# A change to a kernel

A Trainium2 kernel in Tile. Each change is traced through the code before it is run; then its result is given, and at the end why.

## The inputs

From the reference program:

~~~python
kernel_name = 'mk_seq_preln_d1_jaxref_r2_91e817'
def setup_inputs(seed: int=0):
    np.random.seed(seed)
    _w = jnp.asarray
    def _L0_attn_setup():
        import jax, jax.numpy as jnp
        import numpy as np
        import math
        PHI = (1 + math.sqrt(5)) / 2
        TABLE_SIZE = 2048
        TWO_PI = 2.0 * math.pi
        _ang = np.arange(TABLE_SIZE, dtype=np.float32) * (TWO_PI / TABLE_SIZE)
        SIN_T = jnp.asarray(np.sin(_ang))
        COS_T = jnp.asarray(np.cos(_ang))
        def lookup_sin_cos(theta):
            pos = theta / TWO_PI % 1.0 * TABLE_SIZE
            i0f = jnp.floor(pos)
            frac = pos - i0f
            i0 = i0f.astype(jnp.int32) % TABLE_SIZE
            i1 = (i0 + 1) % TABLE_SIZE
            s = SIN_T[i0] * (1.0 - frac) + SIN_T[i1] * frac
            c = COS_T[i0] * (1.0 - frac) + COS_T[i1] * frac
            return (s, c)
        key = jax.random.key(seed)
        ks = jax.random.split(key, 8)
        B, S, D, H = (2, 1024, 512, 16)
        dh = D // H
        return {'x': jax.random.normal(ks[0], (B, S, D), dtype=jnp.float32), 'w_q': jax.random.normal(ks[1], (H, dh), dtype=jnp.float32) * 0.02, 'b_q': jnp.zeros((H, dh), jnp.float32), 'phi_q': jnp.full((H, dh), PHI, jnp.float32), 'w_k': jax.random.normal(ks[2], (H, dh), dtype=jnp.float32) * 0.02, 'b_k': jnp.zeros((H, dh), jnp.float32), 'phi_k': jnp.full((H, dh), PHI, jnp.float32), 'w_v': jax.random.normal(ks[3], (H, dh), dtype=jnp.float32) * 0.02, 'b_v': jnp.zeros((H, dh), jnp.float32), 'w_out': jax.random.normal(ks[4], (D,), dtype=jnp.float32) * 0.02, 'b_out': jnp.zeros((D,), jnp.float32)}
    _L0_attn_in = _L0_attn_setup()
    def _L0_ffn_setup():
        import jax, jax.numpy as jnp
        import numpy as np
        E = 8
        K = 2
        CAPACITY_FACTOR = 1.25
        key = jax.random.key(seed)
        ks = jax.random.split(key, 4)
        B, T, C, H = (8, 1024, 512, 2048)
        x = jax.random.normal(ks[0], (B, T, C), jnp.float32)
        Wr = jax.random.normal(ks[1], (C, E), jnp.float32) * 0.02
        br = jnp.zeros((E,), jnp.float32)
        W1 = jax.random.normal(ks[2], (E, C, H), jnp.float32) * 0.02
        b1 = jnp.zeros((E, H), jnp.float32)
        W2 = jax.random.normal(ks[3], (E, H, C), jnp.float32) * 0.02
        b2 = jnp.zeros((E, C), jnp.float32)
        return {'x': x, 'Wr': Wr, 'br': br, 'W1': W1, 'b1': b1, 'W2': W2, 'b2': b2}
    _L0_ffn_in = _L0_ffn_setup()
    _d = {'L0_attn_x': _L0_attn_in['x'], 'L0_attn_w_q': _L0_attn_in['w_q'], 'L0_attn_b_q': _L0_attn_in['b_q'], 'L0_attn_phi_q': _L0_attn_in['phi_q'], 'L0_attn_w_k': _L0_attn_in['w_k'], 'L0_attn_b_k': _L0_attn_in['b_k'], 'L0_attn_phi_k': _L0_attn_in['phi_k'], 'L0_attn_w_v': _L0_attn_in['w_v'], 'L0_attn_b_v': _L0_attn_in['b_v'], 'L0_attn_w_out': _L0_attn_in['w_out'], 'L0_attn_b_out': _L0_attn_in['b_out'], 'L0_ffn_Wr': _L0_ffn_in['Wr'], 'L0_ffn_br': _L0_ffn_in['br'], 'L0_ffn_W1': _L0_ffn_in['W1'], 'L0_ffn_b1': _L0_ffn_in['b1'], 'L0_ffn_W2': _L0_ffn_in['W2'], 'L0_ffn_b2': _L0_ffn_in['b2']}
    _x0 = _d['L0_attn_x']
    _d['L0_attn_x'] = jax.random.normal(jax.random.fold_in(jax.random.key(seed), 1), (8, 1024, 512), dtype=_x0.dtype)
    del _x0
    return _d
~~~

## The kernel

This version passes the check below.

~~~python
import math
from contextlib import ExitStack
import numpy as np
import concourse.bass as bass
import concourse.tile as tile
from concourse import mybir
from concourse.masks import make_identity
from concourse._compat import with_exitstack
F32 = mybir.dt.float32
I32 = mybir.dt.int32
BF16 = mybir.dt.bfloat16
AF = mybir.ActivationFunctionType
ALU = mybir.AluOpType
AX = mybir.AxisListType
PSUM = bass.MemoryType.PSUM
DRAM = bass.MemoryType.DRAM
P = 128
B, S, D = 8, 1024, 512
H, DH = 16, 32
NT = B * S
NTT = S // P
NCH = D // P
HPC = P // DH
E, HID, TOPK = 8, 2048, 2
CAP = int(S / E * 1.25)
SLOTS = B * CAP
JR = SLOTS // P
NSLOT = E * SLOTS
NHC = HID // P
EPS = 1e-5
TABLE = 2048
STEP = 2.0 * math.pi / TABLE
PER_RAD = TABLE / (2.0 * math.pi)
STEP_ACT = float(np.nextafter(np.float32(STEP), np.float32(0)))
COS_HALF = math.cos(STEP / 2)
LIFT = 2.0 / (2.0 * math.tan(STEP / 2)) ** 2
UNIT = COS_HALF / LIFT
SUM_SHIFT = TABLE / 8
SUM_UNIT = math.sqrt(2.0) * UNIT
ROUNDT = 1.5 * 2.0**23 * TABLE
SPLIT = 1.5 * 2.0**15
SPLIT_MASK = 0x470000FF
SPLIT_BASE = 2.0**15
FUTURE = -1.0e15
@with_exitstack
def preln_attn_moe_kernel(
    ctx: ExitStack,
    tc: tile.TileContext,
    x,
    w_q,
    b_q,
    phi_q,
    w_k,
    b_k,
    phi_k,
    w_v,
    b_v,
    w_out,
    b_out,
    Wr,
    br,
    W1,
    b1,
    W2,
    b2,
    out,
):
    nc = tc.nc
    const = ctx.enter_context(tc.tile_pool(name="const", bufs=1))
    dram = ctx.enter_context(tc.tile_pool(name="dram", bufs=1, space=DRAM))
    xn2_d = dram.tile([NT + P, D], F32, name="xn2_d")
    slot_d = dram.tile([NSLOT + S * TOPK, 2], I32, name="slot_d")
    base_d = dram.tile([NCH, P, 2, S], F32, name="base_d")
    ident = const.tile([P, P], F32, name="ident")
    make_identity(nc, ident)
    quarter_c = const.tile([P, 1], F32, name="quarter_c")
    nc.vector.memset(quarter_c, math.pi / 2)
    split_c = const.tile([P, 1], F32, name="split_c")
    nc.vector.memset(split_c, -(SPLIT_BASE + 0.5))
    ident_b = const.tile([P, P], BF16, name="ident_b")
    nc.vector.tensor_copy(ident_b, ident)
    neg_half = const.tile([P, NTT], F32, name="neg_half")
    nc.vector.memset(neg_half, -0.5)
    ones = const.tile([P, P], F32, name="ones")
    nc.vector.memset(ones, 1.0)
    before = const.tile([P, P], F32, name="before")
    nc.gpsimd.affine_select(
        out=before,
        in_=ones,
        compare_op=ALU.is_gt,
        fill=0.0,
        base=0,
        pattern=[[1, P]],
        channel_multiplier=-1,
    )
    future = const.tile([P, P], BF16, name="future")
    nc.vector.memset(future, 0.0)
    nc.gpsimd.affine_select(
        out=future,
        in_=future,
        compare_op=ALU.is_ge,
        fill=FUTURE,
        base=0,
        pattern=[[1, P]],
        channel_multiplier=-1,
    )
    time_row = const.tile([P, S], F32, name="time_row")
    nc.gpsimd.iota(
        time_row, pattern=[[1, S]], base=0, channel_multiplier=0,
        allow_small_or_imprecise_dtypes=True,
    )
    e_row = const.tile([P, E], F32, name="e_row")
    nc.gpsimd.iota(
        e_row, pattern=[[1, E]], base=0, channel_multiplier=0,
        allow_small_or_imprecise_dtypes=True,
    )
    e_row_low = const.tile([P, E], F32, name="e_row_low")
    nc.vector.tensor_scalar(e_row_low, e_row, float(E), None, ALU.subtract)
    dropped = const.tile([P, NTT, TOPK], F32, name="dropped")
    nc.gpsimd.iota(
        dropped, pattern=[[P * TOPK, NTT], [1, TOPK]], base=NSLOT, channel_multiplier=TOPK,
        allow_small_or_imprecise_dtypes=True,
    )
    wr_sb = const.tile([P, NCH, E], F32, name="wr_sb")
    nc.sync.dma_start(wr_sb, Wr.rearrange("(c p) e -> p c e", p=P))
    br_b = const.tile([P, E], F32, name="br_b")
    nc.sync.dma_start(br_b, br.partition_broadcast(P))
    b1_t = const.tile([P, E * NHC], F32, name="b1_t")
    vecs = const.tile([P, 6 * NCH], F32, name="vecs")
    inv_qk = const.tile([P, 2 * NCH], F32, name="inv_qk")
    def magnitude(t):
        nc.vector.scalar_tensor_tensor(t, t, -1.0, t, ALU.mult, ALU.max)
        nc.vector.tensor_scalar(t, t, 1.0, None, ALU.add)
        nc.vector.reciprocal(t, t)
    def wrap(t, spare):
        nc.vector.tensor_scalar(spare, t, ROUNDT, ROUNDT, ALU.add, ALU.subtract)
        nc.vector.tensor_tensor(t, t, spare, ALU.subtract)
    inv_v = const.tile([P, D], F32, name="inv_v")
    nc.sync.dma_start(inv_v, w_v.rearrange("h d -> (h d)").partition_broadcast(P))
    bias_v = const.tile([P, D], F32, name="bias_v")
    nc.sync.dma_start(bias_v, b_v.rearrange("h d -> (h d)").partition_broadcast(P))
    bias_o = const.tile([P, D], F32, name="bias_o")
    nc.sync.dma_start(bias_o, b_out.partition_broadcast(P))
    inv_o = const.tile([P, H // 2], F32, name="inv_o")
    nc.vector.memset(inv_o, 0.0)
    for a in range(2):
        nc.sync.dma_start(
            inv_o[a * 64 : a * 64 + DH, :],
            w_out.rearrange("(q a d) -> a d q", a=2, d=DH)[a],
        )
    magnitude(inv_o)
    with tc.tile_pool(name="setup", bufs=1) as setup, tc.tile_pool(
        name="setup_ps", bufs=1, space=PSUM
    ) as setup_ps:
        vec_in = setup.tile([6 * NCH, P], F32, name="vec_in")
        for i, v in enumerate((w_q, w_k, b_q, b_k, phi_q, phi_k)):
            nc.sync.dma_start(
                vec_in[i * NCH : (i + 1) * NCH, :], v.rearrange("(c h) d -> c (h d)", h=HPC)
            )
        b1_in = setup.tile([E * NHC, P], F32, name="b1_in")
        nc.sync.dma_start(b1_in, b1.rearrange("e (c p) -> (e c) p", p=P))
        ps = setup_ps.tile([P, 6 * NCH], F32, name="ps_vec")
        nc.tensor.transpose(ps, vec_in, ident[: 6 * NCH, : 6 * NCH])
        nc.vector.tensor_copy(vecs, ps)
        ps = setup_ps.tile([P, P], F32, name="ps_b1")
        nc.tensor.transpose(ps, b1_in, ident)
        nc.vector.tensor_copy(b1_t, ps)
        wqk = vecs[:, : 2 * NCH]
        nc.vector.tensor_copy(inv_qk, wqk)
        magnitude(inv_qk)
        nc.vector.tensor_scalar(inv_qk, inv_qk, PER_RAD, None, ALU.mult)
        spare = setup.tile([P, D], F32, name="spare")
        magnitude(inv_v)
        nc.vector.tensor_scalar(inv_v, inv_v, PER_RAD, None, ALU.mult)
        for t in (bias_v, bias_o):
            nc.vector.tensor_scalar(t, t, PER_RAD, SUM_SHIFT, ALU.mult, ALU.add)
            wrap(t, spare)
        zero = setup.tile([P, D], F32, name="zero")
        nc.vector.memset(zero, 0.0)
        nc.sync.dma_start(out[NT:, :], zero)
        nc.sync.dma_start(xn2_d[NT:, :], zero)
        empty = setup.tile([P, E, JR, 2], I32, name="empty")
        nc.vector.memset(empty, 0)
        nc.gpsimd.iota(
            empty[:, :, :, 0], pattern=[[0, E], [0, JR]], base=NT, channel_multiplier=1
        )
        nc.sync.dma_start(
            slot_d[:NSLOT, :].rearrange("(e p j) c -> p e (j c)", e=E, p=P),
            empty.rearrange("p e j c -> p e (j c)"),
        )
    with ExitStack() as actx:
        actx.enter_context(
            tc.manual_schedule(engines={mybir.EngineType.Activation, mybir.EngineType.PE})
        )
        pool = lambda name, bufs, **kw: actx.enter_context(tc.tile_pool(name=name, bufs=bufs, **kw))
        xp = pool("xp", 2)
        xnp = pool("xnp", 1)
        qkt = pool("qkt", 1)
        trig = pool("trig", 2)
        qkp = pool("qkp", 3)
        vp = pool("vp", 1)
        ep = pool("ep", 1)
        avp = pool("avp", 2)
        small = pool("small", 2)
        row2 = pool("row2", 2)
        ps_sc = pool("ps_sc", 2, space=PSUM)
        ps_av = pool("ps_av", 2, space=PSUM)
        ps_tr = pool("ps_tr", 2, space=PSUM)
        v_tiles = []
        for i in range(2):
            vt = vp.tile([P, NTT, HPC, 2 * DH], F32, name=f"v_{i}", tag=f"v_{i}")
            nc.vector.memset(vt[:, :, :, DH:], 0.0)
            nc.vector.memset(vt[:, :, :, DH : DH + 1], 1.0 / (SUM_UNIT * PER_RAD))
            v_tiles.append(vt)
        def layernorm_stats(xt):
            mv = small.tile([P, NTT, nc.vector.BN_AGGR_DIM], F32, name="mv")
            for t in range(NTT):
                st = small.tile([P, nc.vector.BN_STATS_DIM], F32, name="st")
                nc.vector.bn_stats(st, xt[:, t, :])
                nc.vector.bn_aggr(mv[:, t, :], st)
            rstd = small.tile([P, NTT], F32, name="rstd")
            nc.vector.tensor_scalar(rstd, mv[:, :, 1], EPS, None, ALU.add)
            nc.gpsimd.tensor_tensor(rstd, rstd, neg_half, ALU.pow)
            return mv, rstd
        x_tiles, xn_tiles = {}, {}
        def load_x(b):
            xt = xp.tile([P, NTT, D], F32, name="x_sb")
            src = x[b].rearrange("(t p) d -> p t d", p=P)
            for h in range(2):
                nc.sync.dma_start(xt[:, 4 * h : 4 * h + 4, :], src[:, 4 * h : 4 * h + 4, :])
            x_tiles[b] = xt
        def layernorm1(b):
            xt = x_tiles[b]
            mv, rstd = layernorm_stats(xt)
            xn = xnp.tile([P, NTT, D], F32, name="xn")
            for t in range(NTT):
                nc.vector.tensor_scalar(
                    xn[:, t, :], xt[:, t, :], mv[:, t, 0:1], rstd[:, t : t + 1],
                    ALU.subtract, ALU.mult,
                )
            xn_tiles[b] = xn
        def split(p, f, r):
            nc.vector.tensor_scalar(r, p, ROUNDT, ROUNDT, ALU.add, ALU.subtract)
            nc.vector.tensor_tensor(r, p, r, ALU.subtract)
            nc.vector.tensor_scalar(f, p, SPLIT, None, ALU.add)
            fi = f.bitcast(I32)
            nc.vector.tensor_scalar(fi, fi, SPLIT_MASK, None, ALU.bitwise_and)
        def square(f):
            nc.scalar.activation(f, f, AF.Square, bias=split_c)
        def sine(r):
            nc.scalar.activation(r, r, AF.Sin, scale=STEP_ACT)
        def times(out, f, s):
            nc.vector.scalar_tensor_tensor(out, f, LIFT, s, ALU.add, ALU.mult)
        def qk_pre(n):
            b, c = divmod(n, NCH)
            xn = xn_tiles[b]
            p = qkt.tile([P, 2, S], F32, name="qk_p")
            f = qkt.tile([P, 2, S], F32, name="qk_f")
            r = qkt.tile([P, 2, S], F32, name="qk_r")
            if b == 0:
                for i in range(2):
                    phi = vecs[:, (4 + i) * NCH + c : (4 + i) * NCH + c + 1]
                    bias = vecs[:, (2 + i) * NCH + c : (2 + i) * NCH + c + 1]
                    nc.vector.tensor_scalar(p[:, i, :], time_row, phi, bias, ALU.mult, ALU.add)
                nc.vector.tensor_scalar(p, p, PER_RAD, None, ALU.mult)
                wrap(p, r)
                nc.sync.dma_start(base_d[c], p)
            else:
                nc.sync.dma_start(p, base_d[c])
            for h in range(2):
                ps = ps_tr.tile([P, 4, P], F32, name="ps_t")
                for t in range(4):
                    nc.tensor.transpose(ps[:, t, :], xn[:, 4 * h + t, c * P : (c + 1) * P], ident)
                for i in range(2):
                    cols = p[:, i, 512 * h : 512 * (h + 1)]
                    nc.vector.scalar_tensor_tensor(
                        cols, ps.rearrange("p t q -> p (t q)"),
                        inv_qk[:, i * NCH + c : i * NCH + c + 1], cols, ALU.mult, ALU.add,
                    )
            split(p, f, r)
            return p, f, r
        def qk_abs(st):
            p, f, r = st
            square(f)
            nc.scalar.activation(p, r, AF.Abs)
        def qk_sin(st):
            p, f, r = st
            nc.scalar.activation(p, p, AF.Sin, bias=quarter_c, scale=-STEP_ACT)
            sine(r)
        def qk_post(st):
            c, f, s = st
            times(c, f, c)
            times(s, f, s)
            pairs = []
            for pr in range(2):
                t = qkp.tile([P, 2, S], F32, name="qk")
                for a in range(2):
                    src = slice((2 * pr + a) * DH, (2 * pr + a + 1) * DH)
                    nc.sync.dma_start(t[a * 64 : a * 64 + DH, :, :], c[src, :, :])
                    nc.sync.dma_start(t[a * 64 + DH : a * 64 + 2 * DH, :, :], s[src, :, :])
                pairs.append(t)
            return pairs
        def by_token(t):
            return t.rearrange("p (t f) -> p t f", f=P)
        def along(row, c):
            return row[:, c * P : (c + 1) * P].unsqueeze(1).to_broadcast([P, NTT, P])
        def v_pre(n):
            b, c = divmod(n, NCH)
            p = trig.tile([P, S], F32, name="v_p", bufs=1)
            f = trig.tile([P, S], F32, name="t_f")
            r = trig.tile([P, S], F32, name="t_r")
            p3 = by_token(p)
            nc.vector.tensor_tensor(
                p3, xn_tiles[b][:, :, c * P : (c + 1) * P], along(inv_v, c), ALU.mult
            )
            nc.vector.tensor_tensor(p3, p3, along(bias_v, c), ALU.add)
            split(p, f, r)
            return f, r
        def v_post(n, st):
            heads = lambda t: t.rearrange("p (t a d) -> p t a d", a=HPC, d=DH)
            times(v_tiles[n % 2][:, :, :, :DH], heads(st[0]), heads(st[1]))
        def o_pre(n, p):
            c = n % NCH
            f = trig.tile([P, S], F32, name="t_f")
            r = trig.tile([P, S], F32, name="t_r")
            p3 = by_token(p)
            nc.vector.tensor_tensor(p3, p3, along(bias_o, c), ALU.add)
            split(p, f, r)
            return f, r
        def o_post(n, st):
            f, s = st
            b, ch = divmod(n, NCH)
            times(s, f, s)
            xs = x_tiles[b][:, :, ch * P : (ch + 1) * P]
            nc.vector.scalar_tensor_tensor(xs, by_token(s), SUM_UNIT, xs, ALU.mult, ALU.add)
        def blocks(h):
            return [
                (max(512 * h, kb * P), min(512, 512 * (h + 1) - kb * P)) for kb in range(4 * h + 4)
            ]
        def scores(pair, h):
            es = []
            for kb, (q0, w) in enumerate(blocks(h)):
                ps = ps_sc.tile([P, 2, 512], F32, name="ps_s")
                own = kb >= 4 * h
                for a in range(2):
                    r = slice(a * 64, (a + 1) * 64)
                    nc.tensor.matmul(
                        ps[:, a, :w], lhsT=pair[r, 1, kb * P : (kb + 1) * P],
                        rhs=pair[r, 0, q0 : q0 + w], start=True, stop=not own,
                    )
                if own:
                    for a in range(2):
                        nc.tensor.matmul(
                            ps[:, a, :P], lhsT=ident_b, rhs=future, start=False, stop=True
                        )
                e = ep.tile([P, 2, w], F32, name=f"e_{w}", bufs=6 if w == 512 else 2)
                nc.scalar.activation(
                    e, ps[:, :, :w], AF.Exp, scale=UNIT * UNIT / math.sqrt(2 * DH)
                )
                es.append(e)
                yield es
        def attend(n, pr, h, es):
            vt = v_tiles[n % 2]
            av = ps_av.tile([P, 512], F32, name="av")
            for kb, (q0, w) in enumerate(blocks(h)):
                if kb:
                    yield
                for a in range(2):
                    nc.tensor.matmul(
                        av[a * 64 : (a + 1) * 64, q0 - 512 * h :], lhsT=vt[:, kb, 2 * pr + a, :],
                        rhs=es[kb][:, a, :], start=(kb == 0), stop=(kb == 4 * h + 3),
                    )
            av_sb = avp.tile([P, 512], F32, name="av_sb")
            q = 2 * (n % NCH) + pr
            nc.vector.tensor_scalar(av_sb, av, inv_o[:, q : q + 1], None, ALU.mult)
            yield av_sb
        def run(*gens):
            last, live = [None] * len(gens), list(range(len(gens)))
            while live:
                for i in list(live):
                    try:
                        got = next(gens[i])
                        last[i] = got if got is not None else last[i]
                    except StopIteration:
                        live.remove(i)
            return last
        def turn(pr, h, av_sb, p):
            ps = ps_tr.tile([P, 4, P], F32, name="ps_t")
            for t in range(4):
                nc.tensor.transpose(ps[:, t, :], av_sb[:, t * P : (t + 1) * P], ident)
            av = ps.rearrange("p t (a f) -> p t a f", a=2)
            rec = small.tile([P, 4, 2, 1], F32, name="rec")
            nc.vector.reciprocal(rec, av[:, :, :, DH : DH + 1])
            dst = p.rearrange("p (t a d) -> p t a d", a=HPC, d=DH)
            nc.vector.tensor_tensor(
                dst[:, 4 * h : 4 * h + 4, 2 * pr : 2 * pr + 2, :], av[:, :, :, :DH],
                rec.to_broadcast([P, 4, 2, DH]), ALU.mult,
            )
        scatters = []
        def scatter_some(k):
            for _ in range(min(k, len(scatters))):
                idx, src = scatters.pop(0)
                nc.gpsimd.indirect_dma_start(
                    out=slot_d, out_offset=bass.IndirectOffsetOnAxis(ap=idx, axis=0),
                    in_=src, in_offset=None,
                )
        def router(b):
            xt = x_tiles[b]
            nc.sync.dma_start(
                out[b * S : (b + 1) * S, :].rearrange("(t p) d -> p t d", p=P), xt
            )
            mv, rstd = layernorm_stats(xt)
            prob = small.tile([P, NTT, E], F32, name="prob")
            TT = nc.vector.tensor_tensor
            STT = nc.vector.scalar_tensor_tensor
            def logits(t, xT):
                lg = ps_tr.tile([P, E], F32, name="ps_t")
                for c in range(NCH):
                    nc.tensor.matmul(
                        lg, lhsT=xT[:, c, :], rhs=wr_sb[:, c, :],
                        start=(c == 0), stop=(c == NCH - 1),
                    )
                TT(prob[:, t, :], lg, br_b, ALU.add)
            before_ = None
            for t in range(NTT):
                xn = row2.tile([P, D], F32, name="xn2")
                nc.vector.tensor_scalar(
                    xn, xt[:, t, :], mv[:, t, 0:1], rstd[:, t : t + 1], ALU.subtract, ALU.mult
                )
                r0 = b * S + t * P
                nc.sync.dma_start(xn2_d[r0 : r0 + P, :], xn)
                ps = ps_tr.tile([P, NCH, P], F32, name="ps_t")
                for c in range(NCH):
                    nc.tensor.transpose(ps[:, c, :], xn[:, c * P : (c + 1) * P], ident)
                xT = row2.tile([P, NCH, P], F32, name="xT")
                nc.scalar.copy(xT, ps)
                if before_ is not None:
                    logits(*before_)
                before_ = (t, xT)
                yield
            logits(*before_)
            yield
            def t3(name):
                return small.tile([P, NTT, E], F32, name=name)
            def t2(name):
                return small.tile([P, NTT], F32, name=name)
            def each(t):
                return t.unsqueeze(2).to_broadcast([P, NTT, E])
            def every(t):
                return t.unsqueeze(1).to_broadcast([P, NTT, E])
            top, tmp = t2("top"), t3("tmp")
            nc.vector.tensor_reduce(top, prob, AX.X, ALU.max)
            TT(prob, prob, each(top), ALU.subtract)
            nc.scalar.activation(prob, prob, AF.Exp)
            nc.vector.tensor_reduce(top, prob, AX.X, ALU.add)
            nc.vector.reciprocal(top, top)
            TT(prob, prob, each(top), ALU.mult)
            gate = small.tile([P, NTT, TOPK], F32, name="gate")
            exp_id = small.tile([P, NTT, TOPK], F32, name="exp_id")
            hot = []
            for k in range(TOPK):
                nc.vector.tensor_reduce(gate[:, :, k], prob, AX.X, ALU.max)
                TT(tmp, prob, each(gate[:, :, k]), ALU.is_equal)
                STT(tmp, tmp, -float(E), every(e_row), ALU.mult, ALU.add)
                nc.vector.tensor_reduce(exp_id[:, :, k], tmp, AX.X, ALU.min)
                oh = t3(f"hot_{k}")
                TT(oh, every(e_row_low), each(exp_id[:, :, k]), ALU.is_equal)
                if k + 1 < TOPK:
                    STT(prob, oh, -2.0, prob, ALU.mult, ALU.add)
                hot.append(oh)
            mask, prior = t3("mask"), t3("prior")
            TT(mask, hot[0], hot[1], ALU.add)
            nc.vector.memset(prior[:, 0, :], 0.0)
            for t in range(1, NTT):
                TT(prior[:, t, :], prior[:, t - 1, :], mask[:, t - 1, :], ALU.add)
            yield
            yield
            place = ps_tr.tile([P, NTT, E], F32, name="ps_t")
            flat = lambda t: t.rearrange("p t e -> p (t e)")
            nc.tensor.matmul(flat(place), lhsT=before, rhs=flat(mask), start=True, stop=False)
            nc.tensor.matmul(flat(place), lhsT=ones, rhs=flat(prior), start=False, stop=True)
            spot = small.tile([P, NTT, TOPK], F32, name="spot")
            for k in range(TOPK):
                TT(tmp, hot[k], place, ALU.mult)
                nc.vector.tensor_reduce(spot[:, :, k], tmp, AX.X, ALU.add)
            keep = small.tile([P, NTT, TOPK], F32, name="keep")
            nc.vector.tensor_scalar(keep, spot, float(CAP), None, ALU.is_lt)
            STT(spot, exp_id, float(SLOTS), spot, ALU.mult, ALU.add)
            STT(spot, spot, float(E * SLOTS + b * CAP), dropped, ALU.add, ALU.subtract)
            TT(spot, spot, keep, ALU.mult)
            TT(spot, spot, dropped, ALU.add)
            slot = small.tile([P, NTT, TOPK], I32, name="slot")
            nc.vector.tensor_copy(slot, spot)
            meta = small.tile([P, NTT, TOPK, 2], I32, name="meta")
            nc.gpsimd.iota(
                meta[:, :, :, 0], pattern=[[P, NTT], [0, TOPK]], base=b * S, channel_multiplier=1
            )
            nc.vector.tensor_copy(meta[:, :, :, 1].bitcast(F32), gate)
            for t in range(NTT):
                for k in range(TOPK):
                    scatters.append((slot[:, t, k : k + 1], meta[:, t, k, :]))
            yield
        NCK = B * NCH
        idle = iter(())
        load_x(0)
        layernorm1(0)
        load_x(1)
        qk_st, v_st = qk_pre(0), v_pre(0)
        qk_abs(qk_st)
        qk_sin(qk_st)
        sine(v_st[1])
        square(v_st[0])
        pairs = qk_post(qk_st)
        v_post(0, v_st)
        qk_st, v_st = qk_pre(1), v_pre(1)
        last = None
        route = idle
        for n in range(NCK + 1):
            live, more, late = n < NCK, n + 1 < NCK, last is not None
            scatter_some(4)
            if live:
                pos_n = trig.tile([P, S], F32, name="o_p")
                (e00,) = run(scores(pairs[0], 0))
            if late:
                e11, av10, pos = last
                turn(1, 0, av10, pos)
            if live:
                av11, e01, _ = run(
                    attend(n - 1, 1, 1, e11) if late else idle, scores(pairs[0], 1), route
                )
            else:
                (av11,) = run(attend(n - 1, 1, 1, e11))
            if more:
                qk_abs(qk_st)
                square(v_st[0])
            if live:
                (av00,) = run(attend(n, 0, 0, e00))
            if late:
                turn(1, 1, av11, pos)
                o_st = o_pre(n - 1, pos)
            scatter_some(4)
            if more:
                qk_sin(qk_st)
                sine(v_st[1])
            if late:
                square(o_st[0])
                sine(o_st[1])
            if more:
                next_pairs = qk_post(qk_st)
                v_post(n + 1, v_st)
            if late:
                o_post(n - 1, o_st)
            if live:
                (av01,) = run(attend(n, 0, 1, e01))
                turn(0, 0, av00, pos_n)
            if late and n % NCH == 1 and (n - 1) // NCH + 1 < B and n > 1:
                load_x((n - 1) // NCH + 1)
            route = idle
            if n > 0 and n % NCH == 0:
                route = router(n // NCH - 1)
            if not live:
                run(route)
                break
            if (n + 2) % NCH == 0 and n + 2 < NCK:
                layernorm1((n + 2) // NCH)
            scatter_some(4)
            (e10,) = run(scores(pairs[1], 0))
            if n + 2 < NCK:
                qk_st = qk_pre(n + 2)
                v_st = v_pre(n + 2)
            turn(0, 1, av01, pos_n)
            e11, av10 = run(scores(pairs[1], 1), attend(n, 1, 0, e10))
            scatter_some(4)
            last = (e11, av10, pos_n)
            pairs = next_pairs if more else None
        scatter_some(len(scatters))
    with ExitStack() as fctx:
        pool = lambda name, bufs, **kw: fctx.enter_context(tc.tile_pool(name=name, bufs=bufs, **kw))
        wp = pool("wp", 6)
        hp = pool("hp", 24)
        xep = pool("xep", 2)
        gp = pool("gp", 4)
        yp = pool("yp", 3)
        bp = pool("bp", 2)
        mp = pool("mp", 1)
        ps_h = pool("ps_h", 3, space=PSUM)
        ps_y = pool("ps_y", 3, space=PSUM)
        ps_x = pool("ps_x", 2, space=PSUM)
        meta = mp.tile([P, E, JR, 2], I32, name="slots")
        nc.sync.dma_start(
            meta.rearrange("p e j c -> p e (j c)"),
            slot_d[:NSLOT, :].rearrange("(e p j) c -> p e (j c)", e=E, p=P),
        )
        NQ = 4
        HQ = HID // NQ
        weights = {}
        def load_weights(e):
            w1s, w2s = [], []
            b2_b = bp.tile([P, D], F32, name="b2_b")
            nc.sync.dma_start(b2_b, b2[e].partition_broadcast(P))
            for q in range(NQ):
                t = wp.tile([P, NCH, HQ], F32, name="w1")
                nc.sync.dma_start(
                    t, W1[e, :, q * HQ : (q + 1) * HQ].rearrange("(c p) h -> p c h", p=P)
                )
                w1s.append(t)
            for q in range(NQ):
                t = wp.tile([P, HQ // P, D], F32, name="w2")
                nc.sync.dma_start(
                    t, W2[e, q * HQ : (q + 1) * HQ, :].rearrange("(c p) d -> p c d", p=P)
                )
                w2s.append(t)
            weights[e] = (w1s, w2s, b2_b)
        chunks = []
        for e in range(E):
            for j0 in range(0, JR, 4):
                chunks.append((e, j0, min(4, JR - j0)))
        def gather(e, j0, nj):
            rows_ = []
            for j in range(j0, j0 + nj):
                xg = gp.tile([P, D], F32, name="xg")
                nc.gpsimd.indirect_dma_start(
                    out=xg, out_offset=None, in_=xn2_d,
                    in_offset=bass.IndirectOffsetOnAxis(ap=meta[:, e, j, 0:1], axis=0),
                )
                rows_.append(xg)
            return rows_
        def turn(rows_):
            xe = xep.tile([P, NCH, 4 * P], F32, name="xe")
            for jl, xg in enumerate(rows_):
                ps = ps_x.tile([P, NCH, P], F32, name="ps_g")
                for c in range(NCH):
                    nc.tensor.transpose(ps[:, c, :], xg[:, c * P : (c + 1) * P], ident)
                nc.vector.tensor_copy(xe[:, :, jl * P : (jl + 1) * P], ps)
            return xe
        load_weights(0)
        rows_ = gather(*chunks[0])
        for i, (e, j0, nj) in enumerate(chunks):
            w1s, w2s, b2_b = weights[e]
            nn = nj * P
            xe = turn(rows_)
            if i + 1 < len(chunks):
                rows_ = gather(*chunks[i + 1])
            if j0 == 0 and e + 1 < E:
                load_weights(e + 1)
            hs = []
            for hc in range(NHC):
                ps = ps_h.tile([P, 4 * P], F32, name="ps_hid")
                for c in range(NCH):
                    nc.tensor.matmul(
                        ps[:, :nn],
                        lhsT=w1s[hc // NQ][:, c, (hc % NQ) * P : (hc % NQ + 1) * P],
                        rhs=xe[:, c, :nn], start=(c == 0), stop=(c == NCH - 1),
                    )
                ht = hp.tile([P, 4 * P], F32, name="hid")
                nc.scalar.activation(
                    ht[:, :nn], ps[:, :nn], AF.Relu, bias=b1_t[:, e * NHC + hc : e * NHC + hc + 1]
                )
                hs.append(ht)
            for jl in range(nj):
                ps = ps_y.tile([P, D], F32, name="ps_out")
                for hc in range(NHC):
                    nc.tensor.matmul(
                        ps, lhsT=hs[hc][:, jl * P : (jl + 1) * P], rhs=w2s[hc // NQ][:, hc % NQ, :],
                        start=(hc == 0), stop=(hc == NHC - 1),
                    )
                yt = yp.tile([P, D], F32, name="y")
                nc.vector.tensor_tensor(yt, ps, b2_b, ALU.add)
                nc.vector.tensor_scalar(
                    yt, yt, meta[:, e, j0 + jl, 1:2].bitcast(F32), None, ALU.mult
                )
                nc.gpsimd.indirect_dma_start(
                    out=out,
                    out_offset=bass.IndirectOffsetOnAxis(ap=meta[:, e, j0 + jl, 0:1], axis=0),
                    in_=yt, in_offset=None, compute_op=ALU.add,
                )
_INS = [
    "L0_attn_x", "L0_attn_w_q", "L0_attn_b_q", "L0_attn_phi_q", "L0_attn_w_k", "L0_attn_b_k",
    "L0_attn_phi_k", "L0_attn_w_v", "L0_attn_b_v", "L0_attn_w_out", "L0_attn_b_out",
    "L0_ffn_Wr", "L0_ffn_br", "L0_ffn_W1", "L0_ffn_b1", "L0_ffn_W2", "L0_ffn_b2",
]
def kernel(**inputs):
    import numpy as _np
    import concourse.bacc as _bacc
    import concourse.tile as _tile
    from concourse import mybir as _mybir
    from concourse.bass_utils import run_bass_kernel_spmd as _run
    nc = _bacc.Bacc("TRN2", target_bir_lowering=False, num_devices=1)
    arrays, args = {}, []
    for name in _INS:
        a = _np.ascontiguousarray(inputs[name])
        arrays[f"in_{name}_dram"] = a
        args.append(
            nc.dram_tensor(
                f"in_{name}_dram", a.shape, _mybir.dt.from_np(a.dtype), kind="ExternalInput"
            ).ap()
        )
    args.append(nc.dram_tensor("out_0_dram", (NT + P, D), F32, kind="ExternalOutput").ap())
    with _tile.TileContext(nc) as tc:
        preln_attn_moe_kernel(tc, *args)
    r = _run(nc, [arrays], core_ids=[0])
    return r.results[0]["out_0_dram"][:NT].reshape(B, S, D)
~~~

## The check

Each version is built for the chip and then run in the instruction-level simulator with its race detector on. The run must end, and the outputs must be finite and agree with the reference within bounds. A version can fail by a data race, a semaphore race, a deadlock, NaN or inf, wrong values, a read of memory that it has not written, or a refusal by the build. The simulator fills memory that was never written with NaN and refuses most reads of bytes that still belong to an earlier tile. Tile gives a tile its slot at its first write; tiles of one tag take their slots in the order in which the code first writes them, while other ready work may be reordered; a deadlock over slots is found when the kernel is built.

## Change 1, to the kernel above

~~~diff
--- before.py
+++ after.py
@@ -31,16 +31,17 @@
 TABLE = 2048
 STEP = 2.0 * math.pi / TABLE
 PER_RAD = TABLE / (2.0 * math.pi)
-STEP_ACT = float(np.nextafter(np.float32(STEP), np.float32(0)))
+FINE = 2.0**16
+FRACTION = 0xFFFF
+TURN_SHIFT = 5
+STEP_ACT = float(np.nextafter(np.float32(math.pi / 2.0**31), np.float32(0)))
 COS_HALF = math.cos(STEP / 2)
 LIFT = 2.0 / (2.0 * math.tan(STEP / 2)) ** 2
 UNIT = COS_HALF / LIFT
 SUM_SHIFT = TABLE / 8
 SUM_UNIT = math.sqrt(2.0) * UNIT
-ROUNDT = 1.5 * 2.0**23 * TABLE
-SPLIT = 1.5 * 2.0**15
-SPLIT_MASK = 0x470000FF
-SPLIT_BASE = 2.0**15
+UNITS = PER_RAD * FINE
+ROUNDT = 1.5 * 2.0**23 * TABLE * FINE
 FUTURE = -1.0e15
 @with_exitstack
 def preln_attn_moe_kernel(
@@ -76,7 +77,7 @@
     quarter_c = const.tile([P, 1], F32, name="quarter_c")
     nc.vector.memset(quarter_c, math.pi / 2)
     split_c = const.tile([P, 1], F32, name="split_c")
-    nc.vector.memset(split_c, -(SPLIT_BASE + 0.5))
+    nc.vector.memset(split_c, -0.5)
     ident_b = const.tile([P, P], BF16, name="ident_b")
     nc.vector.tensor_copy(ident_b, ident)
     neg_half = const.tile([P, NTT], F32, name="neg_half")
@@ -168,12 +169,12 @@
         wqk = vecs[:, : 2 * NCH]
         nc.vector.tensor_copy(inv_qk, wqk)
         magnitude(inv_qk)
-        nc.vector.tensor_scalar(inv_qk, inv_qk, PER_RAD, None, ALU.mult)
+        nc.vector.tensor_scalar(inv_qk, inv_qk, UNITS, None, ALU.mult)
         spare = setup.tile([P, D], F32, name="spare")
         magnitude(inv_v)
-        nc.vector.tensor_scalar(inv_v, inv_v, PER_RAD, None, ALU.mult)
+        nc.vector.tensor_scalar(inv_v, inv_v, UNITS, None, ALU.mult)
         for t in (bias_v, bias_o):
-            nc.vector.tensor_scalar(t, t, PER_RAD, SUM_SHIFT, ALU.mult, ALU.add)
+            nc.vector.tensor_scalar(t, t, UNITS, SUM_SHIFT * FINE, ALU.mult, ALU.add)
             wrap(t, spare)
         zero = setup.tile([P, D], F32, name="zero")
         nc.vector.memset(zero, 0.0)
@@ -193,8 +194,8 @@
             tc.manual_schedule(engines={mybir.EngineType.Activation, mybir.EngineType.PE})
         )
         pool = lambda name, bufs, **kw: actx.enter_context(tc.tile_pool(name=name, bufs=bufs, **kw))
-        xp = pool("xp", 2)
-        xnp = pool("xnp", 1)
+        xnp = pool("xnp", 4)
+        xmp = pool("xmp", 1)
         qkt = pool("qkt", 1)
         trig = pool("trig", 2)
         qkp = pool("qkp", 3)
@@ -210,85 +211,100 @@
         for i in range(2):
             vt = vp.tile([P, NTT, HPC, 2 * DH], F32, name=f"v_{i}", tag=f"v_{i}")
             nc.vector.memset(vt[:, :, :, DH:], 0.0)
-            nc.vector.memset(vt[:, :, :, DH : DH + 1], 1.0 / (SUM_UNIT * PER_RAD))
+            nc.vector.memset(vt[:, :, :, DH : DH + 1], 1.0 / (SUM_UNIT * UNITS))
             v_tiles.append(vt)
-        def layernorm_stats(xt):
-            mv = small.tile([P, NTT, nc.vector.BN_AGGR_DIM], F32, name="mv")
-            for t in range(NTT):
+        def inverse_root(var, name):
+            rstd = small.tile([P, var.shape[1]], F32, name=name)
+            nc.vector.tensor_scalar(rstd, var, EPS, None, ALU.add)
+            nc.gpsimd.tensor_tensor(rstd, rstd, neg_half[:, : var.shape[1]], ALU.pow)
+            return rstd
+        xn_tiles, mid_tiles = {}, {}
+        def token_tiles(dram_rows):
+            return dram_rows.rearrange("(t p) d -> p t d", p=P)
+        def load_x(b):
+            halves = []
+            for h in range(2):
+                xt = xnp.tile([P, 4, D], F32, name="xn")
+                nc.sync.dma_start(xt, token_tiles(x[b])[:, 4 * h : 4 * h + 4, :])
+                halves.append(xt)
+            xn_tiles[b] = halves
+        def load_mid(b):
+            xt = xmp.tile([P, NTT, D], F32, name="x_mid")
+            for h in range(2):
+                nc.sync.dma_start(
+                    xt[:, 4 * h : 4 * h + 4, :], token_tiles(x[b])[:, 4 * h : 4 * h + 4, :]
+                )
+            st = small.tile([P, NTT, NCH, nc.vector.BN_STATS_DIM], F32, name="st_mid")
+            mid_tiles[b] = (xt, st)
+        def layernorm1(b, h):
+            xt = xn_tiles[b][h]
+            mv = small.tile([P, 4, nc.vector.BN_AGGR_DIM], F32, name="mv1")
+            for t in range(4):
                 st = small.tile([P, nc.vector.BN_STATS_DIM], F32, name="st")
                 nc.vector.bn_stats(st, xt[:, t, :])
                 nc.vector.bn_aggr(mv[:, t, :], st)
-            rstd = small.tile([P, NTT], F32, name="rstd")
-            nc.vector.tensor_scalar(rstd, mv[:, :, 1], EPS, None, ALU.add)
-            nc.gpsimd.tensor_tensor(rstd, rstd, neg_half, ALU.pow)
-            return mv, rstd
-        x_tiles, xn_tiles = {}, {}
-        def load_x(b):
-            xt = xp.tile([P, NTT, D], F32, name="x_sb")
-            src = x[b].rearrange("(t p) d -> p t d", p=P)
-            for h in range(2):
-                nc.sync.dma_start(xt[:, 4 * h : 4 * h + 4, :], src[:, 4 * h : 4 * h + 4, :])
-            x_tiles[b] = xt
-        def layernorm1(b):
-            xt = x_tiles[b]
-            mv, rstd = layernorm_stats(xt)
-            xn = xnp.tile([P, NTT, D], F32, name="xn")
-            for t in range(NTT):
+            rstd = inverse_root(mv[:, :, 1], "rstd1")
+            for t in range(4):
                 nc.vector.tensor_scalar(
-                    xn[:, t, :], xt[:, t, :], mv[:, t, 0:1], rstd[:, t : t + 1],
+                    xt[:, t, :], xt[:, t, :], mv[:, t, 0:1], rstd[:, t : t + 1],
                     ALU.subtract, ALU.mult,
                 )
-            xn_tiles[b] = xn
-        def split(p, f, r):
-            nc.vector.tensor_scalar(r, p, ROUNDT, ROUNDT, ALU.add, ALU.subtract)
-            nc.vector.tensor_tensor(r, p, r, ALU.subtract)
-            nc.vector.tensor_scalar(f, p, SPLIT, None, ALU.add)
-            fi = f.bitcast(I32)
-            nc.vector.tensor_scalar(fi, fi, SPLIT_MASK, None, ALU.bitwise_and)
+        def split(p, r):
+            nc.vector.tensor_scalar(r, p, TURN_SHIFT, None, ALU.logical_shift_left)
+            nc.vector.tensor_scalar(p, p, FRACTION, None, ALU.bitwise_and)
         def square(f):
-            nc.scalar.activation(f, f, AF.Square, bias=split_c)
+            nc.scalar.activation(f.bitcast(F32), f, AF.Square, bias=split_c, scale=1.0 / FINE)
         def sine(r):
-            nc.scalar.activation(r, r, AF.Sin, scale=STEP_ACT)
+            nc.scalar.activation(r.bitcast(F32), r, AF.Sin, scale=STEP_ACT)
         def times(out, f, s):
-            nc.vector.scalar_tensor_tensor(out, f, LIFT, s, ALU.add, ALU.mult)
-        def qk_pre(n):
+            nc.vector.scalar_tensor_tensor(out, f.bitcast(F32), LIFT, s, ALU.add, ALU.mult)
+        bases = {}
+        def load_base(n):
             b, c = divmod(n, NCH)
-            xn = xn_tiles[b]
-            p = qkt.tile([P, 2, S], F32, name="qk_p")
-            f = qkt.tile([P, 2, S], F32, name="qk_f")
-            r = qkt.tile([P, 2, S], F32, name="qk_r")
+            p = qkt.tile([P, 2, S], F32, name="qk_base")
             if b == 0:
+                r = qkt.tile([P, 2, S], F32, name="qk_c")
                 for i in range(2):
                     phi = vecs[:, (4 + i) * NCH + c : (4 + i) * NCH + c + 1]
                     bias = vecs[:, (2 + i) * NCH + c : (2 + i) * NCH + c + 1]
                     nc.vector.tensor_scalar(p[:, i, :], time_row, phi, bias, ALU.mult, ALU.add)
-                nc.vector.tensor_scalar(p, p, PER_RAD, None, ALU.mult)
+                nc.vector.tensor_scalar(p, p, UNITS, None, ALU.mult)
                 wrap(p, r)
                 nc.sync.dma_start(base_d[c], p)
             else:
                 nc.sync.dma_start(p, base_d[c])
+            bases[n] = p
+        def qk_pre(n):
+            b, c = divmod(n, NCH)
+            base = bases.pop(n)
+            p = qkt.tile([P, 2, S], I32, name="qk_f")
+            r = qkt.tile([P, 2, S], I32, name="qk_r")
             for h in range(2):
                 ps = ps_tr.tile([P, 4, P], F32, name="ps_t")
                 for t in range(4):
-                    nc.tensor.transpose(ps[:, t, :], xn[:, 4 * h + t, c * P : (c + 1) * P], ident)
+                    nc.tensor.transpose(
+                        ps[:, t, :], xn_tiles[b][h][:, t, c * P : (c + 1) * P], ident
+                    )
                 for i in range(2):
-                    cols = p[:, i, 512 * h : 512 * (h + 1)]
+                    cols = (slice(None), i, slice(512 * h, 512 * (h + 1)))
                     nc.vector.scalar_tensor_tensor(
-                        cols, ps.rearrange("p t q -> p (t q)"),
-                        inv_qk[:, i * NCH + c : i * NCH + c + 1], cols, ALU.mult, ALU.add,
+                        p[cols], ps.rearrange("p t q -> p (t q)"),
+                        inv_qk[:, i * NCH + c : i * NCH + c + 1], base[cols], ALU.mult, ALU.add,
                     )
-            split(p, f, r)
-            return p, f, r
+            split(p, r)
+            return p, r
         def qk_abs(st):
-            p, f, r = st
+            f, r = st
             square(f)
-            nc.scalar.activation(p, r, AF.Abs)
+            c = qkt.tile([P, 2, S], F32, name="qk_c")
+            nc.scalar.activation(c, r, AF.Abs)
+            return c, f, r
         def qk_sin(st):
-            p, f, r = st
-            nc.scalar.activation(p, p, AF.Sin, bias=quarter_c, scale=-STEP_ACT)
+            c, f, r = st
+            nc.scalar.activation(c, c, AF.Sin, bias=quarter_c, scale=-STEP_ACT)
             sine(r)
         def qk_post(st):
-            c, f, s = st
+            c, f, s = st[0], st[1], st[2].bitcast(F32)
             times(c, f, c)
             times(s, f, s)
             pairs = []
@@ -302,37 +318,41 @@
             return pairs
         def by_token(t):
             return t.rearrange("p (t f) -> p t f", f=P)
-        def along(row, c):
-            return row[:, c * P : (c + 1) * P].unsqueeze(1).to_broadcast([P, NTT, P])
+        def along(row, c, n=NTT):
+            return row[:, c * P : (c + 1) * P].unsqueeze(1).to_broadcast([P, n, P])
         def v_pre(n):
             b, c = divmod(n, NCH)
-            p = trig.tile([P, S], F32, name="v_p", bufs=1)
-            f = trig.tile([P, S], F32, name="t_f")
-            r = trig.tile([P, S], F32, name="t_r")
-            p3 = by_token(p)
-            nc.vector.tensor_tensor(
-                p3, xn_tiles[b][:, :, c * P : (c + 1) * P], along(inv_v, c), ALU.mult
-            )
-            nc.vector.tensor_tensor(p3, p3, along(bias_v, c), ALU.add)
-            split(p, f, r)
-            return f, r
+            t = trig.tile([P, S], F32, name="v_p", bufs=1)
+            p = t.bitcast(I32)
+            r = trig.tile([P, S], I32, name="t_r")
+            for h in range(2):
+                nc.vector.tensor_tensor(
+                    by_token(t)[:, 4 * h : 4 * h + 4, :],
+                    xn_tiles[b][h][:, :, c * P : (c + 1) * P], along(inv_v, c, 4), ALU.mult,
+                )
+            nc.vector.tensor_tensor(by_token(p), by_token(t), along(bias_v, c), ALU.add)
+            split(p, r)
+            return p, r
+        def heads(t):
+            return t.rearrange("p (t a d) -> p t a d", a=HPC, d=DH)
         def v_post(n, st):
-            heads = lambda t: t.rearrange("p (t a d) -> p t a d", a=HPC, d=DH)
-            times(v_tiles[n % 2][:, :, :, :DH], heads(st[0]), heads(st[1]))
-        def o_pre(n, p):
+            times(v_tiles[n % 2][:, :, :, :DH], heads(st[0]), heads(st[1].bitcast(F32)))
+        def o_pre(n, pos):
             c = n % NCH
-            f = trig.tile([P, S], F32, name="t_f")
-            r = trig.tile([P, S], F32, name="t_r")
-            p3 = by_token(p)
-            nc.vector.tensor_tensor(p3, p3, along(bias_o, c), ALU.add)
-            split(p, f, r)
-            return f, r
+            p = pos.bitcast(I32)
+            r = trig.tile([P, S], I32, name="t_r")
+            nc.vector.tensor_tensor(by_token(p), by_token(pos), along(bias_o, c), ALU.add)
+            split(p, r)
+            return p, r
         def o_post(n, st):
-            f, s = st
+            f, s = st[0], st[1].bitcast(F32)
             b, ch = divmod(n, NCH)
             times(s, f, s)
-            xs = x_tiles[b][:, :, ch * P : (ch + 1) * P]
+            xt, stats = mid_tiles[b]
+            xs = xt[:, :, ch * P : (ch + 1) * P]
             nc.vector.scalar_tensor_tensor(xs, by_token(s), SUM_UNIT, xs, ALU.mult, ALU.add)
+            for t in range(NTT):
+                nc.vector.bn_stats(stats[:, t, ch, :], xt[:, t, ch * P : (ch + 1) * P])
         def blocks(h):
             return [
                 (max(512 * h, kb * P), min(512, 512 * (h + 1) - kb * P)) for kb in range(4 * h + 4)
@@ -374,7 +394,7 @@
             q = 2 * (n % NCH) + pr
             nc.vector.tensor_scalar(av_sb, av, inv_o[:, q : q + 1], None, ALU.mult)
             yield av_sb
-        def run(*gens):
+        def run(*gens, aside=iter(())):
             last, live = [None] * len(gens), list(range(len(gens)))
             while live:
                 for i in list(live):
@@ -383,6 +403,7 @@
                         last[i] = got if got is not None else last[i]
                     except StopIteration:
                         live.remove(i)
+                next(aside, None)
             return last
         def turn(pr, h, av_sb, p):
             ps = ps_tr.tile([P, 4, P], F32, name="ps_t")
@@ -405,11 +426,12 @@
                     in_=src, in_offset=None,
                 )
         def router(b):
-            xt = x_tiles[b]
-            nc.sync.dma_start(
-                out[b * S : (b + 1) * S, :].rearrange("(t p) d -> p t d", p=P), xt
-            )
-            mv, rstd = layernorm_stats(xt)
+            xt, stats = mid_tiles[b]
+            nc.sync.dma_start(token_tiles(out[b * S : (b + 1) * S, :]), xt)
+            mv = small.tile([P, NTT, nc.vector.BN_AGGR_DIM], F32, name="mv")
+            for t in range(NTT):
+                nc.vector.bn_aggr(mv[:, t, :], stats[:, t, :, :].rearrange("p c s -> p (c s)"))
+            rstd = inverse_root(mv[:, :, 1], "rstd")
             prob = small.tile([P, NTT, E], F32, name="prob")
             TT = nc.vector.tensor_tensor
             STT = nc.vector.scalar_tensor_tensor
@@ -473,8 +495,8 @@
             nc.vector.memset(prior[:, 0, :], 0.0)
             for t in range(1, NTT):
                 TT(prior[:, t, :], prior[:, t - 1, :], mask[:, t - 1, :], ALU.add)
-            yield
-            yield
+            for _ in range(6):
+                yield
             place = ps_tr.tile([P, NTT, E], F32, name="ps_t")
             flat = lambda t: t.rearrange("p t e -> p (t e)")
             nc.tensor.matmul(flat(place), lhsT=before, rhs=flat(mask), start=True, stop=False)
@@ -501,23 +523,29 @@
                     scatters.append((slot[:, t, k : k + 1], meta[:, t, k, :]))
             yield
         NCK = B * NCH
-        idle = iter(())
         load_x(0)
-        layernorm1(0)
-        load_x(1)
+        for h in range(2):
+            layernorm1(0, h)
+        load_base(0)
+        load_mid(0)
         qk_st, v_st = qk_pre(0), v_pre(0)
-        qk_abs(qk_st)
+        qk_st = qk_abs(qk_st)
         qk_sin(qk_st)
         sine(v_st[1])
         square(v_st[0])
         pairs = qk_post(qk_st)
         v_post(0, v_st)
+        load_base(1)
         qk_st, v_st = qk_pre(1), v_pre(1)
+        load_base(2)
         last = None
-        route = idle
+        route = iter(())
         for n in range(NCK + 1):
             live, more, late = n < NCK, n + 1 < NCK, last is not None
+            b, c = divmod(n, NCH)
             scatter_some(4)
+            if n > 0 and c == 0:
+                route = router(b - 1)
             if live:
                 pos_n = trig.tile([P, S], F32, name="o_p")
                 (e00,) = run(scores(pairs[0], 0))
@@ -525,13 +553,14 @@
                 e11, av10, pos = last
                 turn(1, 0, av10, pos)
             if live:
-                av11, e01, _ = run(
-                    attend(n - 1, 1, 1, e11) if late else idle, scores(pairs[0], 1), route
+                av11, e01 = run(
+                    attend(n - 1, 1, 1, e11) if late else iter(()), scores(pairs[0], 1),
+                    aside=route if n % NCH == 0 else iter(()),
                 )
             else:
                 (av11,) = run(attend(n - 1, 1, 1, e11))
             if more:
-                qk_abs(qk_st)
+                qk_st = qk_abs(qk_st)
                 square(v_st[0])
             if live:
                 (av00,) = run(attend(n, 0, 0, e00))
@@ -553,23 +582,26 @@
             if live:
                 (av01,) = run(attend(n, 0, 1, e01))
                 turn(0, 0, av00, pos_n)
-            if late and n % NCH == 1 and (n - 1) // NCH + 1 < B and n > 1:
-                load_x((n - 1) // NCH + 1)
-            route = idle
-            if n > 0 and n % NCH == 0:
-                route = router(n // NCH - 1)
             if not live:
-                run(route)
+                run(router(B - 1))
                 break
-            if (n + 2) % NCH == 0 and n + 2 < NCK:
-                layernorm1((n + 2) // NCH)
             scatter_some(4)
             (e10,) = run(scores(pairs[1], 0))
             if n + 2 < NCK:
                 qk_st = qk_pre(n + 2)
                 v_st = v_pre(n + 2)
+            if n + 3 < NCK:
+                load_base(n + 3)
             turn(0, 1, av01, pos_n)
-            e11, av10 = run(scores(pairs[1], 1), attend(n, 1, 0, e10))
+            e11, av10 = run(scores(pairs[1], 1), attend(n, 1, 0, e10), aside=route)
+            for _ in route:
+                pass
+            if c == 0 and b > 0:
+                load_mid(b)
+            if c in (0, 1) and b + 1 < B:
+                if c == 0:
+                    load_x(b + 1)
+                layernorm1(b + 1, c)
             scatter_some(4)
             last = (e11, av10, pos_n)
             pairs = next_pairs if more else None
~~~

### Trace

1. Hunks in order.
- Constants: `FINE`, `FRACTION`, `TURN_SHIFT`, `UNITS` are new; `STEP_ACT` and `ROUNDT` are rescaled; the `SPLIT*` names go.
- `split_c` becomes -0.5; `inv_qk`, `inv_v`, `bias_v`, `bias_o` are scaled by `UNITS`.
- Pools: `xp` is gone, `xnp` has 4 bufs of half batches, `xmp` has 1.
- The ones column of `v_tiles` is rescaled.
- `inverse_root`, `load_x`, `load_mid` (tags `x_mid`, `st_mid`) and `layernorm1(b, h)` are rewritten.
- `split` works on I32. `qk_p` is replaced by `qk_base`, `qk_c` joins, `t_f` goes.
- `v_pre`, `o_pre`, `o_post` change; `o_post` adds `bn_stats` into `st_mid`.
- `run` gains `aside`; `router` takes its statistics from `st_mid` and waits six yields before `place`.
- The main loop moves `load_base`, `load_mid`, `load_x`, `layernorm1` and the start of `router`.

2. Does the fixed point keep its scale? One turn is 2048 * 65536 = 2^27 units. `logical_shift_left` by 5 makes a turn 2^32, so the I32 wrap is the reduction modulo a turn. `STEP_ACT` is just under pi/2^31, so even -2^31 stays inside -pi. `FRACTION` keeps the low 16 bits, and `scale=1.0 / FINE` with bias -0.5 gives a centred fraction. A base within half a turn (2^26) plus about 5 rad (near 1.1e8) is far below 2^31. The scale closes.

3. Are the integer operands legal? `tensor_scalar` with a shift and with `bitwise_and` runs on I32 tiles; the Trainium skill's page on DVE scalar operands says raw-bit mode is exact for AND and for logical shifts, with immediates taken as raw patterns. `square` and `sine` read I32 and write F32 over the same bytes, element for element. The masked fraction is at most 65535, exact in fp32; the shifted turn is rounded relatively, which is harmless. `v_pre` and `o_pre` write I32 over the F32 bytes they read at the same positions.

4. Does SBUF still hold everything, per partition? `xnp` 4 * 8192 = 32768; `xmp` 16384; `qkt` 4 * 8192 = 32768; `trig` 4096 + 8192 + 8192 = 20480; `qkp` 24576; `vp` 16384; `ep` 24576 + 6144 + 4096 + 2048 = 36864; `avp` 4096; `row2` 8192. These sum to 192512. The constants, each small one rounded to 32 bytes, come to 13344. `small`, taking two aggregate values per token, is 3008 * 2 = 6016, with `st_mid` 8*4*6*4 = 768 of the 3008. The total is 211872 against about 208 KiB. It fits by about 1,000 bytes on these assumptions, a thin margin.

5. Do the half tiles rotate safely? `load_x(b + 1)` stands at n = 4b. Four slots hold two batches. At n = 4, batch 2 reuses batch 0's slots, whose last reader is `qk_pre(3)` and `v_pre(3)` at n = 1. `layernorm1(1, 0)` is at n = 0 and `layernorm1(1, 1)` at n = 1; their first use is `qk_pre(4)` at n = 2. This closes.

6. Are `qk_base` and `qk_c` (one buffer each) reused in order? At n = 0, `qk_pre(2)` pops base 2, then `load_base(3)` writes the next one. `load_base(3)` uses `qk_c` as `wrap` scratch; the preceding tile of that tag was consumed by `qk_post(qk_st)` for chunk 1 earlier in the trip, and `qk_abs` takes the next at n = 1. `load_base(4)` at n = 1 reads `base_d[0]`, stored by `load_base(0)`. This closes.

7. Who writes `st_mid`, and when is it read? The writer is `nc.vector.bn_stats(stats[:, t, ch, :], ...)` in `o_post(n - 1, ...)`, one `ch` per call. At n = 1, 2, 3 it writes ch 0, 1, 2 of batch 0. Chunk 3 belongs to `o_post(3, ...)`, which is called at n = 4.

8. The start of the router at n = 4, with b = 1 and c = 0: `route = router(b - 1)` is made at the top of the trip. Then comes `av11, e01 = run(attend(n - 1, 1, 1, e11) ..., scores(pairs[0], 1), aside=route if n % NCH == 0 else iter(()))`. Here `n % NCH == 0` is true, so after the first round `next(aside, None)` runs the router's first segment. That segment issues the store of `xt` to `out`, then `nc.vector.bn_aggr(mv[:, t, :], stats[:, t, :, :]...)` for all eight t, over all four chunks.

9. Could chunk 3 have been written by then? `o_post(n - 1, o_st)` is further down the same trip, after `turn(1, 1, av11, pos)`, and it needs the `av11` that this very `run` returns. So in program order the read of `stats[:, t, 3, :]` precedes its only write. Dependences follow program order, so the later `bn_stats` becomes a write after a read; no schedule can put it first. The old loop set `route = router(n // NCH - 1)` after `o_post` and ran it in the next trip.

10. What do those bytes hold? For batch 0, `st_mid` is the first tile in its slot, and chunk 3's six values per token were never written. The `setup` tiles released earlier total about 6 KiB, next to the constants; by pool order that is where `xnp` opens, and `small` lies far above. So the bytes are untouched NaN fill. `bn_aggr` merges counts, means and variances with NaN, so `mv` is NaN, then `rstd`, `xn`, `xn2_d` and `prob` are NaN.

11. A second consequence: the store of `xt` reads columns 384..511 before the residual add of chunk 3, so `out` would lack that attention term even with good statistics. This is wrong values, behind the NaN.

12. Remaining places. `load_mid(b)` at n = 4b follows `for _ in route: pass`, so `x_mid`'s single slot is rewritten only after the router's reads. At n = 32 `run(router(B - 1))` comes after `o_post(31, ...)`, so the last batch is in order. The six yields before `place` only space instructions.

13. Weighing. The certain fault is the router's early start at n = 4: `bn_aggr` takes a quarter of its input from bytes that no instruction has written. It arrives as NaN at the first aggregate. The same event can be reported as a read of unwritten memory, the close alternative. The missing residual comes behind, and the thin SBUF margin is only a possibility. The forecast is NaN on the way.

Verdict before the run: it produces NaN or inf (chance of passing: 4 in 100).

### Result

The version read memory that it had not written, or went out of bounds.

~~~text
RuntimeError: Attempt to read data for sbuf tensor st_mid_262 (id: 51) accessed memory that's partially uninitialized
~~~

## Trying a fix

Steps 8 to 10 found this fault: `st_mid_262` is the statistics tile of `load_mid`, and `nc.vector.bn_aggr` meets its unwritten chunk 3. The router must start behind `o_post(n - 1, o_st)`; the `attend(n, 0, 1, e01)` run stands there and offers the same nine rounds.

~~~diff
--- before.py
+++ after.py
@@ -556,5 +556,4 @@
                 av11, e01 = run(
                     attend(n - 1, 1, 1, e11) if late else iter(()), scores(pairs[0], 1),
-                    aside=route if n % NCH == 0 else iter(()),
                 )
             else:
@@ -581,5 +580,5 @@
                 o_post(n - 1, o_st)
             if live:
-                (av01,) = run(attend(n, 0, 1, e01))
+                (av01,) = run(attend(n, 0, 1, e01), aside=route)
                 turn(0, 0, av00, pos_n)
             if not live:
~~~

`router` is a generator, so making it early runs nothing. Its first segment now follows the last `bn_stats` and the last residual add, and the drain still precedes `load_mid(b)`. No tile is added, and each `ps_t` of the router is read within its own segment, so a slot deadlock is unlikely. What stays open is what the fault hid: values of the fixed point and the merged statistics, where a near tie in the top two could flip. A pass is likelier. Chance of passing: 82 in 100.

The patched version passed the check.

The run confirms that starting `router` after `o_post` closes the fault, and that slots and values hold in this check; the patched version was not run on a chip. The patch cures the fault and also orders the store of `xt` behind the last residual add. It gives up the overlap with `scores(pairs[0], 1)`. Dropping the first `aside` alone would also start the router late enough, in the `scores(pairs[1], 1)` run. The two hunks were not tested apart.

## Why change 1 failed

The rule is Tile's, and the result agrees with it: dependences follow the order in which the code issues accesses, so a later write cannot supply an earlier read. Before the change, the router was made and run behind `o_post`, and took its statistics from the finished tile.

A chip would be harmed (not run): the code itself stores `xt` to `out` before chunk 3's residual is added.

The trace in hindsight. The cause was right, but the forecast named the wrong kind of failure: NaN, where the run stopped at the read itself. Steps 8 and 9 decided it.

Step 13 is false in "It arrives as NaN at the first aggregate": the simulator refused the read, so no aggregate of the unwritten chunk came out. Step 10's chain "then `rstd`, `xn`, `xn2_d` and `prob` are NaN" was never reached. Its "`small` lies far above" guesses at addresses that are not printed; the message confirms only that part of the tile was unwritten.

The 211872 bytes of step 4 add up from its parts, and a program that reached the simulator settles that space doubt. Step 11's second fault, the early store of `xt`, is gone from the patched version, where the router's first segment follows `o_post`.

To carry over. When a change makes a generator take its statistics from pieces written chunk by chunk, find the trip and line of the last piece's write, and check that the generator's first step that reads that piece is issued after it. Where the checker refuses unwritten reads, expect it to stop at the read, ahead of any NaN.
